# A change to a kernel

A Trainium2 kernel in Tile for eight cores. Each change is traced through the code before it is run; then its result is given, and at the end why.

## The inputs

From the reference program:

~~~python
kernel_name = 'mk_seq_postln_d1_jaxref_r4_4009cc'
~~~

The reference program's inputs, by name, type and shape, before any split over the cores:

~~~text
L0_attn_x: bfloat16 [2, 4096, 256]
L0_attn_sin: bfloat16 [1024, 16]
L0_attn_cos: bfloat16 [1024, 16]
L0_attn_decay: bfloat16 [16, 2, 1]
L0_attn_Wq: bfloat16 [256, 256]
L0_attn_Wv: bfloat16 [256, 256]
L0_attn_Wo: bfloat16 [256, 256]
L0_attn_Wg: bfloat16 [256, 256]
L0_attn_ln_g: bfloat16 [256]
L0_attn_ln_b: bfloat16 [256]
L0_ffn_gate_W: bfloat16 [256, 8]
L0_ffn_W1: bfloat16 [8, 256, 512]
L0_ffn_b1: bfloat16 [8, 512]
L0_ffn_W2: bfloat16 [8, 512, 256]
L0_ffn_b2: bfloat16 [8, 256]
~~~

## The kernel

This version passes the check below.

~~~python
import itertools
import numpy as np
import ml_dtypes
import concourse.bass as bass
import concourse.libnrt as libnrt
import concourse.replica_groups as rgroups
from concourse import mybir
F = mybir.dt.float32
B = mybir.dt.bfloat16
I32 = mybir.dt.int32
U32 = mybir.dt.uint32
ACT = mybir.ActivationFunctionType
ALU = mybir.AluOpType
AX = mybir.AxisListType
C = 56
CP = 64
CH = [2, 2, 2, 2]
EPS = 1e-5
_A = [("id", 128), ("hm", 32), ("bit", 7), ("one", 1), ("e8", 8)]
_B = [("dg", 128), ("off", 128), ("tri", 128), ("io", 64), ("id2", 128)]
def _offsets(spec):
    o, n = {}, 0
    for k, w in spec:
        o[k] = slice(n, n + w)
        n += w
    return o, n
def _tables():
    p = np.arange(128)
    v = {
        "id": np.eye(128),
        "hm": np.stack([(j * 8 + p // 16)[:, None] == np.arange(16)[None] for j in range(2)], 1).reshape(128, 32),
        "bit": np.stack([((127 - p) >> b) & 1 for b in range(7)], 1),
        "one": np.full((128, 1), 1.0 / 256),
        "e8": np.tile(np.arange(8), (128, 1)),
        "dg": np.eye(128) - 1.0 / 256,
        "off": np.full((128, 128), -1.0 / 256),
        "tri": p[:, None] < p[None, :],
        "io": np.tile(np.where(np.arange(64) < C, np.arange(64) + 1, 300), (128, 1)),
        "id2": 2 * np.eye(128),
    }
    return [np.concatenate([np.asarray(v[k], np.float32) for k, _ in s], 1).astype(ml_dtypes.bfloat16) for s in (_A, _B)]
def _carry_masks():
    m = np.zeros((8, 128, 3, 8), np.float32)
    for r in range(8):
        for k in range(3):
            s = r % 4 - 1 - k
            if s >= 0:
                m[r, :, k, (r // 4) * 4 + s] = 1.0
    return m.reshape(8, 128 * 24)
def _phys(arm, r):
    return libnrt.logical_to_physical_core_id(arm.logical - arm.logical % 8 + r, arm.node_id_4)
def _mask(arm, s, r):
    return rgroups.get_dma_mask_from_physical(_phys(arm, s), _phys(arm, r))
def input_shard_spec():
    return {"L0_attn_x": ("core_a", ("core_b", "hbm"), None)}
def kernel(tc, ins, outs):
    nc = tc.nc
    V, S, G, T = nc.vector, nc.scalar, nc.gpsimd, nc.tensor
    x = ins["L0_attn_x"]
    out = outs[0]
    pid = nc.gpsimd.partition_id()
    ta, tb = _tables()
    ca_d = nc.inline_tensor(ta)
    cb_d = nc.inline_tensor(tb)
    msk_d = nc.inline_tensor(_carry_masks())
    (oa, na), (ob_, nb_) = _offsets(_A), _offsets(_B)
    N8 = len(CH)
    with tc.sbuf_pool(name="sb", bufs=1) as sb, tc.sbuf_pool(name="wk", bufs=3) as wk, \
            tc.psum_pool(name="ps", bufs=2) as ps:
        eall = sb.tile([128, 8, 2], F, name="eall")
        every = sb.tile([128, 8, 8 * 256], B, name="every")
        xt = sb.tile([128, 8, 256], B, name="xt")
        csa = sb.tile([128, na], B, name="csa")
        csb = sb.tile([128, nb_], B, name="csb")
        K = {k: csa[:, s] for k, s in oa.items()}
        K.update({k: csb[:, s] for k, s in ob_.items()})
        dec = sb.tile([128, 32], B, name="dec")
        wr = {n: sb.tile([128, 2, 256], B, name="r" + n) for n in ("Wv", "Wq", "Wg", "Wo")}
        rows = sb.tile([36, 128], B, name="rows")
        gw = sb.tile([128, 2, 8], B, name="gw")
        b2r = sb.tile([64, 256], B, name="b2r")
        cmask = sb.tile([128, 3, 8], F, name="cmask")
        W1 = sb.tile([128, 8, 2, 512], B, name="W1")
        W2 = sb.tile([128, 8, 4, 256], B, name="W2")
        def wload(eng, n):
            eng.dma_start(wr[n][:], ins["L0_attn_" + n][:].rearrange("(k p) d -> p k d", p=128))
        nc.sync.dma_start(dec[:], ins["L0_attn_decay"][:].rearrange("h a b -> (h a b)").unsqueeze(0).to_broadcast([128, 32]))
        nc.scalar.dma_start(csa[:], ca_d[:])
        nc.sync.dma_start(xt[:, 0:4], x[0, 0:512, :].rearrange("(b p) d -> p b d", p=128))
        nc.scalar.dma_start(xt[:, 4:8], x[0, 512:1024, :].rearrange("(b p) d -> p b d", p=128))
        wload(nc.sync, "Wv")
        wload(nc.scalar, "Wq")
        wload(nc.sync, "Wg")
        nc.scalar.dma_start(csb[:], cb_d[:])
        wload(nc.sync, "Wo")
        nc.sync.dma_start(rows[0:32], ins["L0_ffn_b1"][:].rearrange("e (c p) -> (e c) p", p=128))
        nc.sync.dma_start(rows[32:34], ins["L0_attn_ln_g"][:].rearrange("(c p) -> c p", p=128))
        nc.sync.dma_start(rows[34:36], ins["L0_attn_ln_b"][:].rearrange("(c p) -> c p", p=128))
        nc.sync.dma_start(gw[:], ins["L0_ffn_gate_W"][:].rearrange("(k p) e -> p k e", p=128))
        ident = K["id"]
        E = mybir.EngineType
        sbt = lambda n, shp, dt=F: sb.tile(shp, dt, name=n)
        mh, warm, wz = sbt("mh", [128, 1]), sbt("warm", [128, 1]), sbt("wz", [128, 512], B)
        sq, fb, R, Q = sbt("sq", [128, 10, 16]), sbt("fb", [128, 7, 16]), sbt("R", [128, 4, 16]), sbt("Q", [128, 8, 16])
        Pb, zb = sbt("Pb", [128, 8, 16], B), sbt("zb", [128, 2, 16], B)
        lamc, lk, tmp16, eloc = sbt("lamc", [128, 2]), sbt("lk", [128, 2]), sbt("tmp16", [128, 2, 16]), sbt("eloc", [128, 2])
        tl, tk = sbt("tl", [128, 2, 16]), sbt("tk", [128, 2, 16])
        coef, cols, gb, nb1 = sbt("coef", [128, 2, 8]), sbt("cols", [128, 36]), sbt("gb", [128, 4]), sbt("nb1", [128, 32])
        WoG, WoB, Ig = (sbt(n, [128, 2, 264], B) for n in ("WoG", "WoB", "Ig"))
        ones, gsn, e8 = sbt("ones", [128, 128], B), sbt("gsn", [128, 8]), sbt("e8", [128, 8])
        xT = sbt("xT", [128, 2, 1024], B)
        wT = {n: sbt("t" + n, [128, 2, 256], B) for n in ("Wv", "Wq", "Wg")}
        most = sbt("most", [128, 1])
        mall = sbt("mall", [128, 8, 1])
        every2 = nc.dram_tensor("every2", [N8, 8, 128, 512], B)
        one1, cnt = sbt("one1", [128, 1], B), sbt("cnt", [1, 64])
        st = sbt("st", [128, 2, 1024])
        carry = sbt("carry", [128, 2])
        hTs = [sbt("hT%d" % i, [128, 4, 2, CP], B) for i in range(8)]
        hm = K["hm"].rearrange("p (j h) -> p j h", j=2)
        bits = K["bit"].unsqueeze(2).to_broadcast([128, 7, 16])
        lam0 = dec[:].rearrange("p (h a) -> p h a", a=2)[:, :, 1]
        def bank(tag, shp, dt=F):
            return ps.tile(shp, dt, name=tag, bufs=3 if tag == "fa" else 1 if tag == "po" else 2)
        def rsq(o, v, shp):
            V.tensor_scalar(o, v, EPS, None, ALU.add)
            G.tensor_tensor(o, o, mh[:].to_broadcast(shp), ALU.pow)
        def cp(eng, dst, src):
            if eng is S:
                S.copy(dst, src)
            else:
                eng.tensor_copy(dst, src)
        def transposes(dst, srcs, eng, tag):
            p = bank(tag, [128, 4, 128], B)
            for i, s_ in enumerate(srcs):
                T.transpose(p[:, i], s_, ident)
            cp(eng, dst, p[:, 0:len(srcs)])
        def wtrans(n, eng, tag):
            transposes(wT[n][:].rearrange("p k (c q) -> p k c q", q=128).rearrange("p k c q -> p (k c) q"),
                       [wr[n][:, c, k * 128:k * 128 + 128] for k in range(2) for c in range(2)], eng, tag)
        def transposes2(b0, eng, tag):
            p = bank(tag, [128, 2, 2, 128], B)
            for k in range(2):
                for b in range(2):
                    T.transpose(p[:, k, b], xt[:, b0 + b, k * 128:k * 128 + 128], ident)
            cp(eng, xT[:, :, b0 * 128:b0 * 128 + 256], p[:].rearrange("p k b q -> p k (b q)"))
        with tc.collective(replica_groups=[list(range(8))], shared_outs=[eall[:], every[:], mall[:], every2[:]], sems=8) as cc:
          with tc.manual_schedule(engines={E.PE, E.DVE, E.Activation, E.Pool, E.SP}):
            V.memset(wz[:], 0.0)
            G.memset(warm[:], 0.0)
            S.activation(warm[:], warm[:], ACT.Tanh)
            pw = bank("ph", [128, 512])
            for _ in range(8):
                T.matmul(pw[:], wz[:, 0:128], wz[:], start=True, stop=True)
            G.memset(b2r[:], 0.0)
            G.dma_start(cmask[:].rearrange("p a b -> p (a b)"), msk_d[bass.ds(pid, 1), :].rearrange("o (p c) -> (o p) c", p=128))
            for b in range(2):
                nc.sync.dma_start(b2r[b * 32:b * 32 + 8], ins["L0_ffn_b2"][:])
            G.memset(mh[:], -0.5)
            G.memset(ones[:], -1.0)
            G.memset(one1[:], 1.0)
            G.memset(most[:], 0.0)
            G.memset(Ig[:], 0.0)
            for h in hTs:
                G.memset(h[:, :, :, C:], 0.0)
            V.tensor_tensor(sq[:, 1], lam0, lam0, ALU.mult)
            V.tensor_copy(sq[:, 0], lam0)
            V.memset(Q[:, 7], 1.0)
            for b in range(1, 4):
                V.tensor_tensor(sq[:, b + 1], sq[:, b], sq[:, b], ALU.mult)
            V.scalar_tensor_tensor(fb[:, 0:4], sq[:, 0:4], 1.0, bits[:, 0:4], ALU.subtract, ALU.mult)
            V.tensor_tensor(sq[:, 5], sq[:, 4], sq[:, 4], ALU.mult)
            V.tensor_scalar(fb[:, 0:4], fb[:, 0:4], 1.0, None, ALU.add)
            V.tensor_tensor(sq[:, 6], sq[:, 5], sq[:, 5], ALU.mult)
            V.tensor_tensor(R[:, 0:2], fb[:, 0:2], fb[:, 2:4], ALU.mult)
            V.tensor_tensor(sq[:, 7], sq[:, 6], sq[:, 6], ALU.mult)
            V.scalar_tensor_tensor(fb[:, 4:7], sq[:, 4:7], 1.0, bits[:, 4:7], ALU.subtract, ALU.mult)
            V.tensor_tensor(sq[:, 8], sq[:, 7], sq[:, 7], ALU.mult)
            V.tensor_copy(Q[:, 6], sq[:, 7])
            V.tensor_scalar(fb[:, 4:7], fb[:, 4:7], 1.0, None, ALU.add)
            V.tensor_tensor(sq[:, 9], sq[:, 8], sq[:, 8], ALU.mult)
            V.tensor_tensor(Q[:, 4:6], Q[:, 6:8], sq[:, 8].unsqueeze(1).to_broadcast([128, 2, 16]), ALU.mult)
            V.tensor_tensor(R[:, 0:2], R[:, 0:2], fb[:, 4:6], ALU.mult)
            V.tensor_tensor(R[:, 2], R[:, 0], fb[:, 6], ALU.mult)
            V.tensor_tensor(Q[:, 0:4], Q[:, 4:8], sq[:, 9].unsqueeze(1).to_broadcast([128, 4, 16]), ALU.mult)
            V.tensor_tensor(R[:, 3], R[:, 1], R[:, 2], ALU.mult)
            V.tensor_tensor(tl[:], hm, sq[:, 0].unsqueeze(1).to_broadcast([128, 2, 16]), ALU.mult)
            V.tensor_tensor(Pb[:], Q[:], R[:, 3].unsqueeze(1).to_broadcast([128, 8, 16]), ALU.mult)
            transposes2(0, S, "py")
            wtrans("Wv", S, "ph")
            zp = bank("fa", [128, 2, 16])
            for k in range(2):
                for j in range(8):
                    T.matmul(zp[:, k], xt[:, j, k * 128:k * 128 + 128], Pb[:, j], start=j == 0, stop=j == 7)
            V.tensor_copy(zb[:], zp[:])
            wtrans("Wq", S, "py")
            ep = bank("fa", [128, 2, 16])
            for j in range(2):
                for k in range(2):
                    T.matmul(ep[:, j], wT["Wv"][:, k, j * 128:j * 128 + 128], zb[:, k], start=k == 0, stop=k == 1)
            V.tensor_tensor(tmp16[:], ep[:], hm, ALU.mult)
            V.tensor_reduce(eloc[:], tmp16[:], AX.X, ALU.add)
            inc = cc.remote_dma_broadcast_einops(eall[:], eloc[:], remote_sem=cc.sems[0], repeat="R p f -> S p R f")
            cc.wait_inc(cc.sems[0], inc, acquire=[eall[:]])
            wtrans("Wg", S, "ph")
            pc = bank("py", [128, 4, 128], B)
            T.transpose(pc[:, 0, 0:36], rows[:], ident[0:36, 0:36])
            po = bank("ph", [128, 4, 128], B)
            for k in range(2):
                for c in range(2):
                    T.transpose(po[:, k * 2 + c], wr["Wo"][:, c, k * 128:k * 128 + 128], ident)
            V.tensor_reduce(lamc[:], tl[:], AX.X, ALU.add)
            V.tensor_tensor(tk[:], hm, sq[:, 9].unsqueeze(1).to_broadcast([128, 2, 16]), ALU.mult)
            V.tensor_copy(cols[:], pc[:, 0, 0:36])
            V.tensor_reduce(lk[:], tk[:], AX.X, ALU.add)
            V.tensor_scalar(gb[:], cols[:, 32:36], 0.5, None, ALU.mult)
            V.tensor_tensor(lk[:], lk[:], lk[:], ALU.mult)
            for j in range(2):
                V.scalar_tensor_tensor(coef[:, j], cmask[:, 2], lk[:, j:j + 1], cmask[:, 1], ALU.mult, ALU.add)
            for j in range(2):
                V.scalar_tensor_tensor(coef[:, j], coef[:, j], lk[:, j:j + 1], cmask[:, 0], ALU.mult, ALU.add)
            pg = bank("py", [128, 2, 8])
            for k in range(2):
                for c in range(2):
                    T.matmul(pg[:, k], wr["Wo"][:, c, k * 128:k * 128 + 128], gw[:, c], start=c == 0, stop=c == 1)
            def fold(w, o):
                for k in range(2):
                    sc = gb[:, o + k:o + k + 1]
                    S.activation(w[:, k, 0:256], po[:, 2 * k:2 * k + 2].rearrange("p a b -> p (a b)"), ACT.Copy, scale=sc)
                    S.activation(w[:, k, 256:264], pg[:, k], ACT.Copy, scale=sc)
            for k in range(2):
                G.tensor_copy(Ig[:, k, k * 128:k * 128 + 128], ident)
                G.tensor_copy(Ig[:, k, 256:264], gw[:, k])
            G.tensor_scalar(nb1[:], cols[:, 0:32], -1.0, None, ALU.mult)
            G.tensor_copy(e8[:], K["e8"])
            for e, h in enumerate(hTs):
                G.tensor_copy(h[:, :, :, C], cols[:, e * 4:e * 4 + 4].unsqueeze(2).to_broadcast([128, 4, 2]))
            D = [dict() for _ in CH]
            first = [sum(CH[:i]) for i in range(N8)]
            def recv_carry():
                ct = sb.tile([128, 2, 8], F, name="ct")
                V.tensor_tensor(ct[:], eall[:].rearrange("p r j -> p j r"), coef[:], ALU.mult)
                V.tensor_reduce(carry[:], ct[:], AX.X, ALU.add)
                V.tensor_copy(W1[:, 0, 0, 0:2], eall[:, 0])
                for e in range(0, 8, 2):
                    for k in range(2):
                        nc.sync.dma_start(W1[:, e:e + 2, k], ins["L0_ffn_W1"][e:e + 2, k * 128:k * 128 + 128, :].rearrange("e p h -> p e h"))
                    nc.sync.dma_start(W2[:, e:e + 2], ins["L0_ffn_W2"][e:e + 2].rearrange("e (c p) d -> p e c d", p=128))
            def pre(ci):
                d = D[ci]
                NB, b0 = CH[ci], first[ci]
                n = NB * 128
                ts = slice(b0 * 128, b0 * 128 + n)
                tg = ("fa", "ph", "py", "fa")[ci]
                if ci:
                    transposes2(b0, S, tg)
                    yield
                pgt = bank(tg, [128, 2, n])
                for j in range(2):
                    for k in range(2):
                        T.matmul(pgt[:, j], wT["Wg"][:, k, j * 128:j * 128 + 128], xT[:, k, ts], start=k == 0, stop=k == 1)
                g2 = sb.tile([128, 2, n], B, name="g2_%d" % ci)
                th = wk.tile([128, 2, n], B, name="th", bufs=2)
                S.activation(th[:], pgt[:], ACT.Tanh, scale=0.5)
                d["g2"] = g2
                d["cx"] = cx = sb.tile([128, NB, 264], F, name="cx_%d" % ci)
                yield
                V.scalar_tensor_tensor(g2[:], th[:], 1.0, pgt[:], ALU.add, ALU.mult)
                yield
                for b in range(NB):
                    pb = bank(tg, [128, 264])
                    for j in range(2):
                        T.matmul(pb[:], xT[:, j, (b0 + b) * 128:(b0 + b) * 128 + 128], Ig[:, j], start=j == 0, stop=False)
                    for j in range(2):
                        T.matmul(pb[:], g2[:, j, b * 128:b * 128 + 128], WoB[:, j], start=False, stop=j == 1)
                    S.copy(cx[:, b], pb[:])
                    yield
            def front(ci):
                d = D[ci]
                NB, b0 = CH[ci], first[ci]
                n = NB * 128
                ts = slice(b0 * 128, b0 * 128 + n)
                g2, cx = d["g2"], d["cx"]
                def proj(w):
                    p = ps.tile([128, 2, n], F, name="fa", bufs=3)
                    for j in range(2):
                        for k in range(2):
                            T.matmul(p[:, j], wT[w][:, k, j * 128:j * 128 + 128], xT[:, k, ts], start=k == 0, stop=k == 1)
                    return p
                y = wk.tile([128, 2, n], B, name="y", bufs=2)
                z1 = wk.tile([128, 2, n], B, name="z1", bufs=2)
                sy = wk.tile([128, 2, n], B, name="sy", bufs=2)
                pv = proj("Wv")
                for j in range(2):
                    ini = carry[:, j:j + 1] if ci == 0 else st[:, j, b0 * 128 - 1:b0 * 128]
                    V.tensor_tensor_scan(st[:, j, ts], lamc[:, j:j + 1].to_broadcast([128, n]), pv[:, j], ini, ALU.mult, ALU.add)
                yield
                pq = proj("Wq")
                V.tensor_tensor(y[:], pq[:], st[:, :, ts], ALU.mult)
                yield
                pcn = ps.tile([128, 2, n], F, name="fa", bufs=3)
                for j in range(2):
                    for k in range(2):
                        T.matmul(pcn[:, j], K["dg"] if k == j else K["off"], y[:, k], start=k == 0, stop=k == 1)
                S.activation(sy[:], pcn[:], ACT.Square)
                V.tensor_tensor(z1[:], pcn[:], g2[:], ALU.mult)
                yield
                pst = ps.tile([128, NB], F, name="fa", bufs=3)
                for b in range(NB):
                    for j in range(2):
                        T.matmul(pst[:, b:b + 1], sy[:, j, b * 128:b * 128 + 128], K["one"], start=j == 0, stop=j == 1)
                ry = wk.tile([128, NB], F, name="ry")
                rsq(ry[:], pst[:], [128, NB])
                pas = []
                for b in range(NB):
                    pa = ps.tile([128, 264], F, name="fa", bufs=3)
                    for j in range(2):
                        T.matmul(pa[:], z1[:, j, b * 128:b * 128 + 128], WoG[:, j], start=j == 0, stop=j == 1)
                    pas.append(pa)
                yield
                r = wk.tile([128, NB, 264], F, name="r", bufs=2)
                mv = wk.tile([128, NB, 2], F, name="mv")
                lg = wk.tile([128, NB, 8], F, name="lg")
                bst = wk.tile([128, NB, V.BN_STATS_DIM], F, name="bst")
                for b in range(NB):
                    V.scalar_tensor_tensor(r[:, b], pas[b][:], ry[:, b:b + 1], cx[:, b], ALU.mult, ALU.add)
                for b in range(NB):
                    V.bn_stats(bst[:, b], r[:, b, 0:256])
                for b in range(NB):
                    V.bn_aggr(mv[:, b], bst[:, b])
                for b in range(NB):
                    V.scalar_tensor_tensor(lg[:, b], gsn[:], mv[:, b, 0:1], r[:, b, 256:264], ALU.mult, ALU.add)
                r1 = wk.tile([128, NB], F, name="r1")
                rsq(r1[:], mv[:, :, 1], [128, NB])
                m8 = wk.tile([128, NB, 8], F, name="m8")
                i8 = wk.tile([128, NB, 8], U32, name="i8")
                for b in range(NB):
                    V.max(m8[:, b], lg[:, b])
                for b in range(NB):
                    V.max_index(i8[:, b], m8[:, b], lg[:, b])
                ix = wk.tile([128, NB, 2], F, name="ix")
                V.tensor_copy(ix[:], i8[:, :, 0:2])
                M = wk.tile([128, NB, 2, 8], F, name="M")
                V.tensor_tensor(M[:], e8[:].unsqueeze(1).unsqueeze(1).to_broadcast([128, NB, 2, 8]),
                                ix[:].unsqueeze(3).to_broadcast([128, NB, 2, 8]), ALU.is_equal)
                mk = wk.tile([128, NB, 8], B, name="mk")
                V.tensor_tensor(mk[:], M[:, :, 0], M[:, :, 1], ALU.add)
                yield
                prk2 = ps.tile([128, 2, NB, 8], F, name="fa", bufs=3)
                prk = prk2[:, 0]
                T.matmul(prk.rearrange("p a b -> p (a b)"), K["tri"], mk[:].rearrange("p a b -> p (a b)"), start=True, stop=True)
                T.matmul(prk2[0:1, 1].rearrange("p a b -> p (a b)"), one1[:], mk[:].rearrange("p a b -> p (a b)"), start=True, stop=True)
                rkb = wk.tile([128, NB, 8], B, name="rkb")
                V.scalar_tensor_tensor(rkb[:], prk, 1.0, mk[:], ALU.add, ALU.mult)
                S.copy(cnt[:, b0 * 8:(b0 + NB) * 8], prk2[0:1, 1].rearrange("p a b -> p (a b)"))
                nm = wk.tile([128, NB], F, name="nm")
                V.scalar_tensor_tensor(nm[:], mv[:, :, 0], -1.0, r1[:], ALU.mult, ALU.mult)
                x1 = wk.tile([128, NB, 256], B, name="x1", bufs=4)
                for b in range(NB):
                    S.activation(x1[:, b], r[:, b, 0:256], ACT.Identity, bias=nm[:, b:b + 1], scale=r1[:, b:b + 1])
                io = K["io"].unsqueeze(1).to_broadcast([128, 8, CP])
                Sds = []
                for b in range(NB):
                    Sd = wk.tile([128, 8, CP], B, name="Sd")
                    V.tensor_tensor(Sd[:], io, rkb[:, b].unsqueeze(2).to_broadcast([128, 8, CP]), ALU.is_equal)
                    Sds.append(Sd)
                Sw = wk.tile([128, NB, 8, CP], B, name="Sw", bufs=4)
                XS = [wk.tile([128, 8, NB, C], B, name="XS%d" % k) for k in range(2)]
                ST = wk.tile([128, NB, 4, 128], B, name="ST", bufs=4)
                d.update(x1=x1, XS=XS, ST=ST)
                yield
                for b in range(NB):
                    Sd = Sds[b]
                    for k in range(2):
                        px = ps.tile([128, 8, C], F, name="fa", bufs=3)
                        T.matmul(px[:], x1[:, b, k * 128:k * 128 + 128], Sd[:, :, 0:C], start=True, stop=True)
                        cp(S if k else V, XS[k][:, :, b], px[:])
                    yield
                bc8 = lambda a: a.unsqueeze(2).to_broadcast([128, NB, 8])
                d8 = wk.tile([128, NB, 8], F, name="d8")
                V.tensor_tensor(d8[:], m8[:], m8[:, :, 0:1].to_broadcast([128, NB, 8]), ALU.subtract)
                V.tensor_tensor(d8[:], d8[:], bc8(r1[:]), ALU.mult)
                ex = wk.tile([128, NB, 8], F, name="ex")
                S.activation(ex[:], d8[:], ACT.Exp)
                Z = wk.tile([128, NB], F, name="Z")
                V.tensor_reduce(Z[:], ex[:], AX.X, ALU.add)
                den = wk.tile([128, NB], F, name="den")
                V.scalar_tensor_tensor(den[:], Z[:], 1e-8, ex[:, :, 0], ALU.mult, ALU.add)
                V.tensor_tensor(den[:], den[:], ex[:, :, 1], ALU.add)
                V.reciprocal(den[:], den[:])
                w12 = wk.tile([128, NB, 2], F, name="w12")
                V.tensor_tensor(w12[:], ex[:, :, 0:2], den[:].unsqueeze(2).to_broadcast([128, NB, 2]), ALU.mult)
                V.tensor_tensor(M[:], M[:], w12[:].unsqueeze(3).to_broadcast([128, NB, 2, 8]), ALU.mult)
                cw = wk.tile([128, NB, 8], F, name="cw")
                V.tensor_tensor(cw[:], M[:, :, 0], M[:, :, 1], ALU.add)
                for b in range(NB):
                    G.tensor_tensor(Sw[:, b], Sds[b][:], cw[:, b].unsqueeze(2).to_broadcast([128, 8, CP]), ALU.mult)
                G.tensor_copy(Sw[:, :, :, C], cw[:])
                cwb = wk.tile([128, NB, 32], B, name="cwb", bufs=4)
                G.memset(cwb[:], 0.0)
                G.tensor_copy(cwb[:, :, 0:8], cw[:])
                co = wk.tile([128, NB, 8], B, name="co", bufs=4)
                G.tensor_scalar(co[:], rkb[:], float(C), None, ALU.is_gt)
                G.tensor_tensor(co[:], co[:], cw[:], ALU.mult)
                d.update(Sw=Sw, cwb=cwb, co=co)
                yield
            def scatter(ci):
                d, NB = D[ci], CH[ci]
                ST, Sw, cwb = d["ST"], d["Sw"], d["cwb"]
                for b in range(NB):
                    transposes(ST[:, b], [Sw[:, b, 2 * q:2 * q + 2].rearrange("p a b -> p (a b)") for q in range(4)], S, "fa")
                    yield
                pct = ps.tile([32 * NB, 128], B, name="fa", bufs=3)
                T.transpose(pct[:], cwb[:].rearrange("p a b -> p (a b)"), ident)
                d["cwT"] = wk.tile([32 * NB, 128], B, name="cwT", bufs=4)
                S.copy(d["cwT"][:], pct[:])
                yield
            def first_layer(ci, e):
                d, NB = D[ci], CH[ci]
                if e == 0:
                    d["ye"] = wk.tile([128, 4, NB, 256], B, name="ye", bufs=4)
                w = NB * C
                ph = ps.tile([128, 4, w], F, name="ph")
                for c in range(4):
                    for k in range(2):
                        T.matmul(ph[:, c], W1[:, e, k, c * 128:c * 128 + 128], d["XS"][k][:, e].rearrange("p a b -> p (a b)"), start=k == 0, stop=k == 1)
                V.tensor_tensor(hTs[e][:, :, 0:NB, 0:C], ph[:].rearrange("p c (b s) -> p c b s", s=C),
                                nb1[:, e * 4:e * 4 + 4].unsqueeze(2).unsqueeze(3).to_broadcast([128, 4, NB, C]), ALU.max)
            def second_layer(ci, q, blocks, eng):
                d = D[ci]
                n = len(blocks)
                py = ps.tile([128, n, 256], F, name="py")
                for b in blocks:
                    for c in range(4):
                        for i in range(2):
                            T.matmul(py[i * 64:i * 64 + 64, b - blocks[0]], hTs[2 * q + i][:, c, b], W2[:, 2 * q + i, c], start=c == 0, stop=c == 3)
                cp(eng, d["ye"][:, q, blocks[0]:blocks[0] + n], py[:])
            def combine(ci, blocks, tag, dst=None):
                d = D[ci]
                n, g0 = len(blocks), first[ci] + blocks[0]
                last = n < CH[ci]
                if dst is not None:
                    ob = dst
                elif ci < 2:
                    ob = wk.tile([128, n, 256], B, name="ob")[:]
                    d["ob"] = ob
                else:
                    ob = every[:, 0, g0 * 256:(g0 + n) * 256].rearrange("p (b d) -> p b d", d=256)
                mv2 = wk.tile([128, n, 2], F, name="mv2")
                po2 = bank(tag, [128, n, 256])
                for k, b in enumerate(blocks):
                    T.matmul(po2[:, k], K["id2"], d["x1"][:, b], start=True, stop=False)
                    T.matmul(po2[:, k], d["cwT"][b * 32:b * 32 + 32], b2r[b * 32:b * 32 + 32], start=False, stop=False)
                    for q in range(4):
                        T.matmul(po2[:, k], d["ST"][:, b, q], d["ye"][:, q, b], start=False, stop=q == 3)
                    bst = wk.tile([128, V.BN_STATS_DIM], F, name="bst2")
                    V.bn_stats(bst[:], po2[:, k])
                    V.bn_aggr(mv2[:, k], bst[:])
                    yield
                r2 = wk.tile([128, n], F, name="r2")
                rsq(r2[:], mv2[:, :, 1], [128, n])
                yield
                if last:
                    V.tensor_scalar(ob[:, 0, :], po2[:, 0], mv2[:, 0, 0:1], r2[:, 0:1], ALU.subtract, ALU.mult)
                else:
                    nm2 = wk.tile([128, n], F, name="nm2")
                    V.scalar_tensor_tensor(nm2[:], mv2[:, :, 0], -1.0, r2[:], ALU.mult, ALU.mult)
                    for k in range(n):
                        S.activation(ob[:, k, :], po2[:, k], ACT.Identity, bias=nm2[:, k:k + 1], scale=r2[:, k:k + 1])
                yield
            def store(g0, n):
                for a_ in range(2):
                    dst = out[a_].rearrange("(r b p) d -> p r b d", r=4, p=128)
                    src = every[:, a_ * 4:a_ * 4 + 4].rearrange("p r (b d) -> p r b d", d=256)
                    for b in range(g0, g0 + n):
                        nc.sync.dma_start(dst[:, :, b], src[:, :, b])
            sems = iter(cc.sems[1:])
            def send(ci, blocks):
                d = D[ci]
                n, g0 = len(blocks), first[ci] + blocks[0]
                cs = slice(g0 * 256, (g0 + n) * 256)
                sem = next(sems)
                if ci < 2:
                    inc = cc.remote_dma_broadcast_einops(every[:, :, cs], d["ob"].rearrange("p a b -> p (a b)"), remote_sem=sem, repeat="R p f -> S p R f")
                    cc.wait_inc(sem, inc, acquire=[every[:, :, cs]])
                    store(g0, n)
                    return
                for arm in tc.SwitchCoreId([E.Pool, E.SP], n=128):
                    rk_ = arm.logical % 8
                    if rk_:
                        a = libnrt.CoreAddress.from_physical(_phys(arm, 0))
                        cc.remote_dma(every[:, rk_, cs], every[:, 0, cs], remote_sem=sem,
                                      pid=a.pnc, routing_id=a.rid, dma_engine_mask=_mask(arm, rk_, 0))
                    else:
                        cc.wait_entry_barrier(synchronizes=[])
                        tot = sum(bin(_mask(arm, s, 0)).count("1") for s in range(1, 8))
                        cc.wait_inc(sem, tot, acquire=[every[:, :, cs]])
                        store(g0, n)
            def tell():
                V.tensor_reduce(most[0:1], cnt[:], AX.X, ALU.max)
                sem = next(sems)
                inc = cc.remote_dma_broadcast_einops(mall[:], most[:], remote_sem=sem, repeat="R p f -> S p R f")
                cc.wait_inc(sem, inc, acquire=[mall[:]])
                full = sbt("full", [1, 1], I32)
                V.tensor_reduce(full[:], mall[0:1].rearrange("p r f -> p (r f)"), AX.X, ALU.max)
                return full
            def spill(cis):
                one = lambda nm, shp, dt=B: wk.tile(shp, dt, name=nm, bufs=1)
                xo, coT, row, ho, aT = (one(nm, [128, n_, 4, 128]) for nm, n_ in (("xo", 2), ("coT", 1), ("row", 1), ("ho", 4), ("aT", 2)))
                pair = [(D[ci], b) for ci in cis for b in range(CH[ci])]
                px = [bank("py", [128, 4, 128], B) for _ in range(2)]
                pc_ = bank("ph", [128, 4, 128], B)
                for n_, (d, b) in enumerate(pair):
                    for k in range(2):
                        T.transpose(px[k][:, n_], d["x1"][:, b, k * 128:k * 128 + 128], ident)
                    T.transpose(pc_[0:8, n_], d["co"][:, b], ident)
                for k in range(2):
                    V.tensor_copy(xo[:, k], px[k][:])
                V.tensor_copy(coT[0:8, 0], pc_[0:8])
                acc = [bank("fa", [128, 4, 128]) for _ in range(2)]
                for e in range(8):
                    pw_ = bank("fa", [128, 4, 128])
                    T.matmul(pw_[:], ident[0:8, e:e + 1].to_broadcast([8, 128]), coT[0:8, 0], start=True, stop=True)
                    V.tensor_copy(row[:, 0], pw_[:])
                    for c in range(4):
                        ph_ = bank("ph", [128, 4, 128])
                        for k in range(2):
                            T.matmul(ph_[:], W1[:, e, k, c * 128:c * 128 + 128], xo[:, k], start=k == 0, stop=k == 1)
                        V.scalar_tensor_tensor(ho[:, c], ph_[:], nb1[:, e * 4 + c:e * 4 + c + 1], row[:, 0], ALU.max, ALU.mult)
                    for c in range(4):
                        for k in range(2):
                            T.matmul(acc[k][:], W2[:, e, c, k * 128:k * 128 + 128], ho[:, c], start=e == 0 and c == 0, stop=e == 7 and c == 3)
                for k in range(2):
                    V.tensor_copy(aT[:, k], acc[k][:])
                for n_, (d, b) in enumerate(pair):
                    pb_ = bank("py", [128, 2, 128], B)
                    for k in range(2):
                        T.transpose(pb_[:, k], aT[:, k, n_], ident)
                    x1b = d["x1"][:, b]
                    V.scalar_tensor_tensor(x1b, pb_[:].rearrange("p a b -> p (a b)"), 0.5, x1b, ALU.mult, ALU.add)
            def step(g, n=1):
                for _ in range(n):
                    if next(g, g) is g:
                        return False
                return True
            def drain(g):
                while step(g):
                    pass
            pres = [pre(i) for i in range(N8)]
            fronts = [front(i) for i in range(N8)]
            step(pres[0])
            fold(WoB, 2)
            fold(WoG, 0)
            pe = bank("py", [128, 8])
            for k in range(2):
                T.matmul(pe[:], ones[:], gw[:, k], start=k == 0, stop=k == 1)
            V.tensor_copy(gsn[:], pe[:])
            recv_carry()
            step(fronts[0])
            step(fronts[0])
            step(pres[0])
            step(pres[1])
            step(pres[1])
            step(fronts[0])
            step(pres[0], 2)
            step(fronts[0])
            step(pres[1], 2)
            step(pres[2], 2)
            step(fronts[0])
            step(pres[1])
            step(fronts[0])
            step(fronts[0], 2)
            step(fronts[0])
          if True:
            drain(fronts[0])
            scat = [scatter(i) for i in range(N8)]
            both = [0, 1]
            todo = []
            lag = None
            fill = itertools.chain(pres[1], fronts[1], pres[2], scat[0], fronts[2], pres[3], scat[1], fronts[3], scat[2], scat[3])
            def work():
                if todo:
                    if isinstance(todo[0], tuple):
                        send(*todo.pop(0))
                    elif not step(todo[0]):
                        todo.pop(0)
                        work()
            for ci in range(N8):
                drain(pres[ci])
                drain(fronts[ci])
                for q in range(4):
                    for i in range(2):
                        first_layer(ci, 2 * q + i)
                        step(fill, 2)
                        if ci == N8 - 1:
                            work()
                    if lag:
                        second_layer(*lag, both if lag[0] < N8 - 1 else [0], S)
                        if lag[1] == 3:
                            drain(scat[lag[0]])
                            todo += [combine(lag[0], both, "po"), (lag[0], both)]
                    lag = (ci, q)
                    step(fill, 2)
                    work()
            for t in todo:
                send(*t) if isinstance(t, tuple) else drain(t)
            z = N8 - 1
            full = tell()
            second_layer(z, 3, [0], S)
            drain(scat[z])
            c0, c1 = combine(z, [0], "fa"), combine(z, [1], "fa")
            for q in range(4):
                second_layer(z, q, [1], V if q % 2 else S)
                step(c0)
            send(z, [0])
            drain(c1)
            send(z, [1])
            full = nc.values_load(full[:], min_val=0, max_val=128)
            with tc.If(full > C, preferred_fallthrough_block=True):
                spill([0, 1])
                spill([2, 3])
                sem, inc = next(sems), 0
                for ci in range(N8):
                    ob = wk.tile([128, 2, 256], B, name="ob")
                    drain(combine(ci, both, "po", ob[:]))
                    inc += cc.remote_dma_broadcast_einops(every2[ci], ob[:].rearrange("p a b -> p (a b)"), remote_sem=sem, repeat="R p f -> S R p f")
                cc.wait_inc(sem, inc, acquire=[every2[:]])
                for ci in range(N8):
                    for r_ in range(8):
                        t0 = (r_ % 4) * 1024 + ci * 256
                        nc.sync.dma_start(out[r_ // 4, t0:t0 + 256, :].rearrange("(b p) d -> p b d", p=128), every2[ci, r_].rearrange("p (b d) -> p b d", d=256))
~~~

## The check

Each version is built for the chip and then run in the instruction-level simulator with its race detector on. The run must end, and the outputs must be finite and agree with the reference within bounds. A version can fail by a data race, a semaphore race, a deadlock, NaN or inf, wrong values, a read of memory that it has not written, or a refusal by the build. The simulator fills memory that was never written with NaN and refuses most reads of bytes that still belong to an earlier tile. Tile gives a tile its slot at its first write; tiles of one tag take their slots in the order in which the code first writes them, while other ready work may be reordered; a deadlock over slots is found when the kernel is built.

## Change 1, to the kernel above

~~~diff
--- before.py
+++ after.py
@@ -121,7 +121,7 @@
         bits = K["bit"].unsqueeze(2).to_broadcast([128, 7, 16])
         lam0 = dec[:].rearrange("p (h a) -> p h a", a=2)[:, :, 1]
         def bank(tag, shp, dt=F):
-            return ps.tile(shp, dt, name=tag, bufs=3 if tag == "fa" else 1 if tag == "po" else 2)
+            return ps.tile(shp, dt, name=tag, bufs=1 if tag in ("po", "fb") else 2)
         def rsq(o, v, shp):
             V.tensor_scalar(o, v, EPS, None, ALU.add)
             G.tensor_tensor(o, o, mh[:].to_broadcast(shp), ALU.pow)
@@ -268,7 +268,7 @@
                 V.scalar_tensor_tensor(g2[:], th[:], 1.0, pgt[:], ALU.add, ALU.mult)
                 yield
                 for b in range(NB):
-                    pb = bank(tg, [128, 264])
+                    pb = bank("fa" if ci > 1 else tg, [128, 264])
                     for j in range(2):
                         T.matmul(pb[:], xT[:, j, (b0 + b) * 128:(b0 + b) * 128 + 128], Ig[:, j], start=j == 0, stop=False)
                     for j in range(2):
@@ -282,7 +282,7 @@
                 ts = slice(b0 * 128, b0 * 128 + n)
                 g2, cx = d["g2"], d["cx"]
                 def proj(w):
-                    p = ps.tile([128, 2, n], F, name="fa", bufs=3)
+                    p = ps.tile([128, 2, n], F, name="fa", bufs=2)
                     for j in range(2):
                         for k in range(2):
                             T.matmul(p[:, j], wT[w][:, k, j * 128:j * 128 + 128], xT[:, k, ts], start=k == 0, stop=k == 1)
@@ -298,14 +298,14 @@
                 pq = proj("Wq")
                 V.tensor_tensor(y[:], pq[:], st[:, :, ts], ALU.mult)
                 yield
-                pcn = ps.tile([128, 2, n], F, name="fa", bufs=3)
+                pcn = ps.tile([128, 2, n], F, name="fa", bufs=2)
                 for j in range(2):
                     for k in range(2):
                         T.matmul(pcn[:, j], K["dg"] if k == j else K["off"], y[:, k], start=k == 0, stop=k == 1)
                 S.activation(sy[:], pcn[:], ACT.Square)
                 V.tensor_tensor(z1[:], pcn[:], g2[:], ALU.mult)
                 yield
-                pst = ps.tile([128, NB], F, name="fa", bufs=3)
+                pst = ps.tile([128, NB], F, name="fa", bufs=2)
                 for b in range(NB):
                     for j in range(2):
                         T.matmul(pst[:, b:b + 1], sy[:, j, b * 128:b * 128 + 128], K["one"], start=j == 0, stop=j == 1)
@@ -313,12 +313,12 @@
                 rsq(ry[:], pst[:], [128, NB])
                 pas = []
                 for b in range(NB):
-                    pa = ps.tile([128, 264], F, name="fa", bufs=3)
+                    pa = ps.tile([128, 264], F, name="fa", bufs=2)
                     for j in range(2):
                         T.matmul(pa[:], z1[:, j, b * 128:b * 128 + 128], WoG[:, j], start=j == 0, stop=j == 1)
                     pas.append(pa)
                 yield
-                r = wk.tile([128, NB, 264], F, name="r", bufs=2)
+                r = wk.tile([128, NB, 264], F, name="r", bufs=3)
                 mv = wk.tile([128, NB, 2], F, name="mv")
                 lg = wk.tile([128, NB, 8], F, name="lg")
                 bst = wk.tile([128, NB, V.BN_STATS_DIM], F, name="bst")
@@ -332,6 +332,7 @@
                     V.scalar_tensor_tensor(lg[:, b], gsn[:], mv[:, b, 0:1], r[:, b, 256:264], ALU.mult, ALU.add)
                 r1 = wk.tile([128, NB], F, name="r1")
                 rsq(r1[:], mv[:, :, 1], [128, NB])
+                yield
                 m8 = wk.tile([128, NB, 8], F, name="m8")
                 i8 = wk.tile([128, NB, 8], U32, name="i8")
                 for b in range(NB):
@@ -346,7 +347,7 @@
                 mk = wk.tile([128, NB, 8], B, name="mk")
                 V.tensor_tensor(mk[:], M[:, :, 0], M[:, :, 1], ALU.add)
                 yield
-                prk2 = ps.tile([128, 2, NB, 8], F, name="fa", bufs=3)
+                prk2 = bank("fb", [128, 2, NB, 8])
                 prk = prk2[:, 0]
                 T.matmul(prk.rearrange("p a b -> p (a b)"), K["tri"], mk[:].rearrange("p a b -> p (a b)"), start=True, stop=True)
                 T.matmul(prk2[0:1, 1].rearrange("p a b -> p (a b)"), one1[:], mk[:].rearrange("p a b -> p (a b)"), start=True, stop=True)
@@ -372,7 +373,7 @@
                 for b in range(NB):
                     Sd = Sds[b]
                     for k in range(2):
-                        px = ps.tile([128, 8, C], F, name="fa", bufs=3)
+                        px = bank("fb" if ci else ("ph", "py", "fa", "fb")[2 * b + k], [128, 8, C])
                         T.matmul(px[:], x1[:, b, k * 128:k * 128 + 128], Sd[:, :, 0:C], start=True, stop=True)
                         cp(S if k else V, XS[k][:, :, b], px[:])
                     yield
@@ -408,9 +409,9 @@
                 d, NB = D[ci], CH[ci]
                 ST, Sw, cwb = d["ST"], d["Sw"], d["cwb"]
                 for b in range(NB):
-                    transposes(ST[:, b], [Sw[:, b, 2 * q:2 * q + 2].rearrange("p a b -> p (a b)") for q in range(4)], S, "fa")
+                    transposes(ST[:, b], [Sw[:, b, 2 * q:2 * q + 2].rearrange("p a b -> p (a b)") for q in range(4)], S, "fb")
                     yield
-                pct = ps.tile([32 * NB, 128], B, name="fa", bufs=3)
+                pct = bank("fb", [32 * NB, 128], B)
                 T.transpose(pct[:], cwb[:].rearrange("p a b -> p (a b)"), ident)
                 d["cwT"] = wk.tile([32 * NB, 128], B, name="cwT", bufs=4)
                 S.copy(d["cwT"][:], pct[:])
@@ -567,6 +568,7 @@
             step(pres[1], 2)
             step(pres[2], 2)
             step(fronts[0])
+            step(fronts[0])
             step(pres[1])
             step(fronts[0])
             step(fronts[0], 2)
@@ -577,7 +579,18 @@
             both = [0, 1]
             todo = []
             lag = None
-            fill = itertools.chain(pres[1], fronts[1], pres[2], scat[0], fronts[2], pres[3], scat[1], fronts[3], scat[2], scat[3])
+            def mix(*gs):
+                gs = list(gs)
+                while gs:
+                    for g in list(gs):
+                        if not step(g):
+                            gs.remove(g)
+                        else:
+                            yield
+            def early(i):
+                return itertools.islice(fronts[i], 5)
+            fill = itertools.chain(pres[1], early(1), mix(fronts[1], itertools.chain(pres[2], early(2))), scat[0],
+                                   mix(itertools.chain(fronts[2], scat[1]), itertools.chain(pres[3], early(3))), fronts[3], scat[2], scat[3])
             def work():
                 if todo:
                     if isinstance(todo[0], tuple):
~~~

### Trace

1. The diff, hunk by hunk.
- `bank`: tag `fa` falls from 3 PSUM slots to 2; the new tag `fb` gets 1, `po` keeps 1, and all others have 2.
- `pre`: `pb` uses tag `fa` when `ci > 1`, else `tg`.
- `front`: `proj`, `pcn`, `pst` and `pa` say `bufs=2`; SBUF tag `r` goes from 2 to 3 slots.
- `front`: a new `yield` after `rsq(r1...)`; `prk2` moves to `fb`; `px` moves to `fb`, or for `ci == 0` to `ph`, `py`, `fa`, `fb` in turn.
- `scatter`: the transposes and `pct` move to `fb`.
- Script: one more `step(fronts[0])`; `fill` becomes a mix of generators through `mix` and `early`.

2. PSUM total. Before: fa 3 + ph 2 + py 2 + po 1 = 8. After: fa 2 + ph 2 + py 2 + po 1 + fb 1 = 8. The Trainium skill's PSUM page gives 8 banks of 2 KiB per partition. The largest tiles, [128, 4, 128] fp32 among them, are 2048 bytes, and `px` is 8 * 56 * 4 = 1792 bytes, each within one bank. Space closes.

3. SBUF growth: one more `r` slot of 2 * 264 * 4 = 2112 bytes per partition. Growth is small, and no total is formed here.

4. Does `front` itself fit in two `fa` slots? Its first writes run `pv`, `pq`, `pcn`, `pst`, `pa0`, `pa1`, and for `ci == 0` one `px` after them. `pst` is read by `V.tensor_scalar` inside `rsq`, written before `pa0`. With `pst` in slot A, `pa0` takes B and `pa1` takes A once that read is done. Both `pa` tiles then stay live until `V.scalar_tensor_tensor(r[:, b], pas[b][:], ...)` in the next step. So no other `fa` tile may be first written between those two steps if a reader of it must run before `r`.

5. The manual section between them, for `fronts[0]`: `step(pres[1], 2)` and `step(pres[2], 2)`. `pres[1]` uses `ph` for `pgt` and, since `ci > 1` is false, for `pb`. `pres[2]` uses `py` for its transposes and `pgt`. No `fa` write falls there. Earlier, `step(pres[0], 2)` writes two `pb` in `fa`, each copied by `S.copy(cx[:, b], pb[:])` before the pas step. Closed.

6. The extra `step(fronts[0])` count. `front` now yields after scan, y, pcn, pas, r (new), mk, prk, px b0, px b1, and the last. The script steps 2, 1, 1, then 1, 1 (new), 1, 2, 1: ten in all, and `drain(fronts[0])` finishes. The pairing is kept: the new call reaches `mk` and the call after `pres[1]` reaches `prk2`. `px` for `ci == 0` takes `ph`, `py`, `fa`, `fb`. `py` holds the `pgt` of `pres[2]` in one slot, leaving one. `prk2` in the single `fb` slot is read by V (`rkb`) and S (`cnt`) before the fourth `px` in program order. Closed.

7. Mixed fill. `early(1)` runs five steps of `fronts[1]`, ending with `r`, so its `pas` pair opens and closes before `mix` starts. Inside the first `mix`, the remainder of `fronts[1]` touches only `fb`, while `pres[2]` then `early(2)` touch `py` and `fa`. In the second, `fronts[2]` and `scat[1]` use `fb`; `pres[3]` then `early(3)` use `fa`. Does `pas` ever sit open beside another `fa` writer? `pres[3]` is exhausted before `early(3)` in its chain, and the main loop writes `ph`, `py` and `po` only. A `drain(pres[ci])` or `drain(fronts[ci])` from the loop exhausts a generator, after which its chain goes on to the next generator, and `mix` removes a member once `step` on it returns False. No generator is entered twice. Closed by `itertools.chain` and `gs.remove(g)`.

8. `fb` with one slot: `prk2`, `px`, the transposes and `pct` each have their reader coded right after the write, before the next `fb` first write. `Sd` has three slots and two per front; the next front's `Sd` comes after step five, hence outside `early`, and is reached only after the previous front has been drained. No cycle is seen.

9. The tail: `c0` and `c1` each hold one `fa` bank, `po2` of [128, 1, 256]. `c0` is stepped to its end and `c1` is drained, so two slots suffice.

10. `spill` is not in the diff, but it calls `bank("fa", ...)`, whose count changed. It has `acc = [bank("fa", [128, 4, 128]) for _ in range(2)]` and, per expert, `pw_ = bank("fa", [128, 4, 128])`. Is the slot given at the call or at the first write? At the first write. So for e = 0 the order is: `pw_` first (matmul with `ident`), then `acc[0]` and `acc[1]` at c = 0.
- `pw_`(0) takes slot A. `V.tensor_copy(row[:, 0], pw_[:])` frees it.
- `acc[0]` takes slot B; `acc[1]` takes A after that copy.
- e = 1: `pw_`(1) needs a slot. A and B hold `acc[1]` and `acc[0]`.

11. When do those release? `T.matmul(acc[k][:], W2[:, e, c, ...], ho[:, c], ..., stop=e == 7 and c == 3)` writes them through e = 7, and `V.tensor_copy(aT[:, k], acc[k][:])` reads them after. The e = 1 accumulation needs `ho`, which needs `row`, which needs `pw_`(1). So `pw_`(1) waits on the release of an `acc`, and that release waits on matmuls that depend on `pw_`(1). That is a cycle.

12. Can reordering or the condition escape it? First writes of a tag keep code order, and even another order leaves three tiles live at once against two slots. `tc.If(full > C, ...)` is decided at run time, but its body is traced and scheduled at build, with `spill([0, 1])` inside it. With three slots, two `acc` plus one `pw_` fit exactly; with two they cannot. `ph` in the same loop has two slots and each `ph_` is consumed at once, so it adds nothing.

13. Weighing. The main path closes for the new tags and interleavings. The spill path holds two accumulators in `fa` across eight experts while asking for a third `fa` slot from e = 1 on. This is certain on every schedule and independent of the input, since the build must schedule the conditional body. The forecast is a slot deadlock found when the kernel is built.

Verdict before the run: it deadlocks (chance of passing: 3 in 100).

### Result

The version deadlocked.

~~~text
concourse.bass_interp.DeadlockException: Deadlock detected!
Tile fa_2384 (needed by I-2385, InstMatmult from kernel.py::524) is waiting for a slot of tag 'fa' (without tag= or offset=, a tile's tag is its name) of pool 'ps' (bufs=2); all of that tag's slots are held by fa_2355, fa_2356.
Tile ph_2395 (needed by I-2396, InstMatmult from kernel.py::529) is waiting for a slot of tag 'ph' (without tag= or offset=, a tile's tag is its name) of pool 'ps' (bufs=2); all of that tag's slots are held by ph_2387, ph_2391.
If the tiles on a line above must be live at the same time, raise bufs= for their tag or give some of them another tag.
Core 0, ins I-2386, InstTensorCopy from kernel.py::525 deadlocked waiting for instruction I-2385, InstMatmult from kernel.py::524 to complete in instruction I-2386
Core 0, ins I-2390, InstTensorScalarPtr from kernel.py::530 deadlocked waiting for instruction I-2386, InstTensorCopy from kernel.py::525 to complete in instruction I-2390
Core 0, ins I-2394, InstTensorScalarPtr from kernel.py::530 deadlocked waiting for instruction I-2386, InstTensorCopy from kernel.py::525 to complete in instruction I-2394
Core 0, ins I-2397, InstMatmult from kernel.py::529 deadlocked waiting for instruction I-2396, InstMatmult from kernel.py::529 to start in instruction I-2397
Core 0, ins I-2398, InstTensorScalarPtr from kernel.py::530 deadlocked waiting for instruction I-2397, InstMatmult from kernel.py::529 to complete in instruction I-2398
Core 0, ins I-2400, InstMatmult from kernel.py::529 deadlocked waiting for instruction I-2396, InstMatmult from kernel.py::529 to start in instruction I-2400
Core 0, ins I-2402, InstTensorScalarPtr from kernel.py::530 deadlocke
~~~

## Trying a fix

Steps 10 to 12 found this fault. `fa_2355` and `fa_2356` are the two `acc` tiles, and `fa_2384` is `pw_` for e = 1. The `ph_2395` line follows from it: I-2390 and I-2394 wait for the `row` copy I-2386. `pw_` needs a slot outside `fa`.

~~~diff
--- before.py
+++ after.py
@@ -521,5 +521,5 @@
                 acc = [bank("fa", [128, 4, 128]) for _ in range(2)]
                 for e in range(8):
-                    pw_ = bank("fa", [128, 4, 128])
+                    pw_ = bank("py", [128, 4, 128])
                     T.matmul(pw_[:], ident[0:8, e:e + 1].to_broadcast([8, 128]), coT[0:8, 0], start=True, stop=True)
                     V.tensor_copy(row[:, 0], pw_[:])
~~~

In `spill`, `py` holds only the two `px` tiles, freed by the `xo` copies before `pw_` is needed, and `pb_`, written after the expert loop. Each `pw_` is freed by its `row` copy, while `acc` keeps both `fa` slots. A [128, 4, 128] fp32 tile fills one bank, so the total stays at 8. The remaining risk is a fault in the new main-path interleaving that the deadlock hid; the slot counts there close. Chance of passing: 91 in 100.

The patched version passed the check.

The run confirms that `pw_` in `py` removes the deadlock and that no other fault stops this check; the patched version was not run on a chip. The patch cures the fault for the check and keeps every line of change 1, with no wait beyond slot reuse in `py`. The step reordering, `mix`, `early` and the `fb` moves passed only together, so none is proven alone. The output printed here does not show whether `full > C` held, so the pass shows that the body of `spill` can be scheduled, and not that it ran and gave right values.

## Why change 1 failed

A tile takes its slot at its first write, as the check's text states, and holds it until its last use; the message shows both `fa` slots still held by the accumulators, whose later matmuls and final copies had not yet run. Both accumulators live across all eight experts, so the tag they share with `pw_` needs a third slot from the second expert on. The first kernel gave `fa` three slots, exactly two accumulators plus one `pw_`, and that protected these lines; change 1 cut `bank` to two.

On a chip. The build stops while the instructions are being ordered, so no program exists and nothing reaches a chip.

The trace in hindsight. Steps 10 to 12 decided it, and their cycle is the one that the message shows.

Step 12 is false in "each `ph_` is consumed at once": the reader `V.scalar_tensor_tensor(ho[:, c], ph_[:], ..., row[:, 0], ...)` also needs `row`, so both `ph` slots were held at the stop. Its conclusion that `ph` is not the cause stands.

The step counts of step 6 recount right: ten yields in `front`, and ten steps from nine calls, one of which takes two. The doubts about `mix`, `early` and `fb` in steps 5 to 9 are settled only for the check, by the patched version, which passes with those lines unchanged.

To carry over. When a change lowers the slot count of a shared tag, list every user of that tag, including conditional paths outside the diff, and count the tiles live together on every loop trip, not only the first: from the second trip on, accumulators already hold their slots.
